# A change to a kernel

A Trainium2 kernel in raw Bass. Each change is traced through the code before it is run; then its result is given, and at the end why.

## The inputs

From the reference program:

~~~python
kernel_name = 'mk_macaron_d1_jaxref_r8_69a2a2'
_drawn_inputs = setup_inputs
def setup_inputs(seed: int=0):
    np.random.seed(seed)
    _w = jnp.asarray
    def _L0_attn_setup():
        import jax, jax.numpy as jnp
        import numpy as np
        COSINE_SIM_SCALE = 8.0
        LN_EPS = 1e-05
        HEADS = 8
        def _l2norm(t, eps=1e-12):
            return t * jax.lax.rsqrt(jnp.sum(t * t, axis=-1, keepdims=True) + eps)
        key = jax.random.key(seed)
        k1, k2, k3 = jax.random.split(key, 3)
        b, n, dim = (2, 256, 128)
        inner = 64
        return {'x': jax.random.normal(k1, (b, n, dim), dtype=jnp.float32), 'ln_w': jnp.ones((dim,), dtype=jnp.float32), 'ln_b': jnp.zeros((dim,), dtype=jnp.float32), 'w_qkv': jax.random.normal(k2, (dim, 3 * inner), dtype=jnp.float32) * 0.02, 'w_out': jax.random.normal(k3, (inner, dim), dtype=jnp.float32) * 0.02}
    _L0_attn_in = _L0_attn_setup()
    def _L0_ffn_setup():
        import jax, jax.numpy as jnp
        import numpy as np
        TEMPERATURE = 0.5
        CAPACITY_FACTOR = 1.25
        TOP_K = 1
        key = jax.random.key(seed)
        ks = jax.random.split(key, 5)
        B, S, D, H, E = (4, 256, 128, 256, 8)
        s = 0.02
        return {'x': jax.random.normal(ks[0], (B, S, D), jnp.float32), 'gate_w': jax.random.normal(ks[1], (E, D), jnp.float32) * s, 'gate_b': jnp.zeros((E,), jnp.float32), 'rms_w': jnp.ones((E,), jnp.float32), 'w1': jax.random.normal(ks[2], (E, D, H), jnp.float32) * s, 'b1': jnp.zeros((E, H), jnp.float32), 'w2': jax.random.normal(ks[3], (E, H, D), jnp.float32) * s, 'b2': jnp.zeros((E, D), jnp.float32)}
    _L0_ffn_in = _L0_ffn_setup()
    _d = {'L0_attn_x': _L0_attn_in['x'], 'L0_attn_ln_w': _L0_attn_in['ln_w'], 'L0_attn_ln_b': _L0_attn_in['ln_b'], 'L0_attn_w_qkv': _L0_attn_in['w_qkv'], 'L0_attn_w_out': _L0_attn_in['w_out'], 'L0_ffn_gate_w': _L0_ffn_in['gate_w'], 'L0_ffn_gate_b': _L0_ffn_in['gate_b'], 'L0_ffn_rms_w': _L0_ffn_in['rms_w'], 'L0_ffn_w1': _L0_ffn_in['w1'], 'L0_ffn_b1': _L0_ffn_in['b1'], 'L0_ffn_w2': _L0_ffn_in['w2'], 'L0_ffn_b2': _L0_ffn_in['b2']}
    _x0 = _d['L0_attn_x']
    _d['L0_attn_x'] = jax.random.normal(jax.random.fold_in(jax.random.key(seed), 1), (2, 1024, 128), dtype=_x0.dtype)
    del _x0
    return _d
def setup_inputs(seed=0):
    import zlib
    import numpy as np
    out = dict(_drawn_inputs(seed))
    spreads = {'L0_attn_ln_w': (1.0, 0.6),
     'L0_attn_ln_b': (0.0, 0.8),
     'L0_ffn_gate_b': (0.0, 0.8),
     'L0_ffn_rms_w': (1.0, 0.6),
     'L0_ffn_b1': (0.0, 0.1),
     'L0_ffn_b2': (0.0, 0.1)}
    factors = {'L0_attn_w_qkv': 4.813, 'L0_attn_w_out': 4.617, 'L0_ffn_gate_w': 8.0}
    for name, (base, spread) in spreads.items():
        noise = np.random.default_rng([zlib.crc32(name.encode()), seed]).standard_normal(out[name].shape)
        drawn = base * np.exp(spread * noise) if base else spread * noise
        out[name] = jnp.asarray(drawn.astype(out[name].dtype))
    for name, factor in factors.items():
        out[name] = (out[name] * factor).astype(out[name].dtype)
    return out
~~~

## The kernel

This version passes the check below. Parts that the changes do not touch are left out, as marked.

~~~python
from contextlib import ExitStack
import concourse.bass as bass
import numpy as np
from concourse import mybir
from concourse.alu_op_type import AluOpType as ALU
P = 128
BATCH, SEQ, DIM = 2, 1024, 128
TOKENS = BATCH * SEQ
TILES = TOKENS // P
GROUP_TILES = 4
GROUP = GROUP_TILES * P
GROUPS = TOKENS // GROUP
EXPERTS, HIDDEN = 8, 256
CHUNKS = EXPERTS * HIDDEN // P
WEIGHT_PARTS = 4
PART = CHUNKS * P // WEIGHT_PARTS
WARM_UP = 12
LAG = 3
RING = 4
# ... lines 20 to 35 left out
LAST = GROUPS - 1
# ... lines 37 to 52 left out
COL_B1, COL_LNW, COL_LNB, COL_GATE = 0, CHUNKS, CHUNKS + 1, CHUNKS + 2
SMALL = CHUNKS + 2 + EXPERTS
# ... lines 55 to 60 left out
def build(nc, x, ln_w, ln_b, w_qkv, w_out, gate_w, gate_b, rms_w, w1, b1, w2, b2, out):
# ... lines 62 to 68 left out
    with ctx:
# ... lines 70 to 73 left out
        x_sb = sb("x_sb", [P, TILES, DIM])
# ... lines 75 to 77 left out
        w_raw = sb("w_raw", [P, 2 * CHUNKS * P])
        w1_raw, w2_raw = w_raw[:, 0:CHUNKS * P], w_raw[:, CHUNKS * P:2 * CHUNKS * P]
        w1_hi = sb("w1_hi", [P, CHUNKS * P], f32r)
        w1_lo = sb("w1_lo", [P, CHUNKS * P], f32r)
        w2_hi = sb("w2_hi", [P, CHUNKS * P], f32r)
        w2_lo = sb("w2_lo", [P, CHUNKS * P], f32r)
        h = sb("h", [P, RING, GROUP])
        h_hi = sb("h_hi", [P, RING, GROUP], f32r)
        h_lo = sb("h_lo", [P, RING, GROUP], f32r)
# ... lines 87 to 147 left out
        gate_mm, gate_logits_done, gate_self, gate_rms_done, gate_shifted, gate_tanh_done, gate_ready = (
            sem(n) for n in ("gate_mm", "gate_logits_done", "gate_self", "gate_rms_done", "gate_shifted", "gate_tanh_done",
                             "gate_ready"))
        up_done, gelu_done, h_hi_done, split_done, down_done = (
            sem(n) for n in ("up_done", "gelu_done", "h_hi_done", "split_done", "down_done"))
        cols_zero = sem("cols_zero")
        y_evac, y_t, resid = sem("y_evac"), sem("y_t"), sem("resid")
        qkv_mm, qkv_copied, sq_done, seed_done, newton_done, qkn_done, hi16_done, stack_done, stack_t, qT_done, kT_done = (
            sem(n) for n in ("qkv_mm", "qkv_copied", "sq_done", "seed_done", "newton_done", "qkn_done", "hi16_done",
                             "stack_done", "stack_t", "qT_done", "kT_done"))
        scores_done, exp_done, mask_done, pv_done = (sem(n) for n in ("scores_done", "exp_done", "mask_done", "pv_done"))
        v_zero = sem("v_zero")
        o_copied, rden_done, o_scaled_done, o_ready = sem("o_copied"), sem("rden_done"), sem("o_scaled_done"), sem("o_ready")
        o_zero = sem("o_zero")
        job_filled, job_emptied = sem("job_filled"), sem("job_emptied")
        units = [(b, qg, quad) for b in range(BATCH) for qg in range(Q_GROUPS) for quad in range(QUADS)]
        steps = []
        for u, (b, qg, quad) in enumerate(units):
            items = score_items(qg)
            for k, item in enumerate(items):
                for pair in range(2):
                    steps.append(dict(unit=u, b=b, qg=qg, quad=quad, pair=pair, item=item, first=(k == 0),
                                      last=(k == len(items) - 1), local=k,
                                      diagonal=any(kt >= GROUP_TILES * qg for kt, *_ in item)))
        masks_until, n_masks = [], 0
        for st in steps:
            n_masks += len(st["item"]) if st["diagonal"] else 0
            masks_until.append(n_masks)
        quad_steps = len(steps) // 2
        quads_until_unit = [max(i for i, st in enumerate(steps) if st["unit"] == u) // 2 + 1 for u in range(len(units))]
        last_quad = [n - 1 for n in quads_until_unit]
        halves = ((0, 1), (2, 3))
        SEED_OPS = 4
        pairs = len(units) // QUADS
        first_of_pair = [0] + [quads_until_unit[QUADS * i - 1] for i in range(1, pairs)]
        q1, q2, q3 = first_of_pair[1:]
        jobs = [(q1, "ln", LAST), (q1 + 1, "project", (0, 0)), (q1 + 2, "project", (0, 1)),
                (q1 + 5, "qkv", 0), (q1 + 6, "qkv", 1), (q1 + 7, "q_stack", LAST - 1), (q1 + 8, "k_stack", LAST - 1),
                (q1 + 12, "q_stack", LAST), (q2 + 1, "k_stack", LAST),
                (q2 + 4, "project", (1, 0)), (q2 + 5, "project", (1, 1)),
                (q3 + 1, "project", (2, 0)), (q3 + 2, "project", (2, 1)), (q3 + 5, "ffn_ln", 0),
                (quad_steps, "project", (pairs - 1, None))]
        assert len({at for at, *_ in jobs}) == len(jobs)
        job_number = {(kind, arg): n for n, (_, kind, arg) in enumerate(jobs)}
        def score_set(s):
            return s % 2 if s < 4 else (s - 2) % S_SETS
        def set_reader(s):
            return s - 2 if s in (2, 3) else None if s == 4 or s < 2 else s - S_SETS
        def output_bank(pair):
            return 7 - pair % 2
        def job_bank(n):
            at = jobs[n][0]
            return 13 - output_bank(steps[2 * min(at, quad_steps - 1)]["unit"] // QUADS)
        def pair_of_job(n):
            return steps[2 * min(jobs[n][0], quad_steps - 1)]["unit"] // QUADS
        def v_part(quad):
            return slice(SPREAD * quad, SPREAD * quad + HEAD_DIM)
        def v_of(tiles, quad):
            return v_ones[:, tiles, 4 * quad:4 * quad + 4, v_part(quad)]
# ... lines 207 to 225 stand in the diff
            return AT_ZERO if (layer, g) == (0, 0) else AT_LAST if (layer, g) == (0, LAST) else AT_THIRD if (layer, g) == (0, 2) else AT_FIRST if (layer, g) == (1, 0) else AT
        def v_columns(qkv, quad):
            at = 2 * INNER + INNER // QUADS * quad
            return qkv[:, :, at:at + INNER // QUADS].rearrange("p t (h d) -> p t h d", h=4)
        def zero_fill(eng, tiles, done):
            eng.memset(v_ones[:, tiles, 0:4, HEAD_DIM + 1:ROW], 0.0).then_inc(done, 1)
            eng.memset(v_ones[:, tiles, 4:8, 0:SPREAD], 0.0).then_inc(done, 1)
            eng.memset(v_ones[:, tiles, 4:8, SPREAD + HEAD_DIM + 1:ROW], 0.0).then_inc(done, 1)
        def qkv_banks(p):
            return (BANK_LN, BANK_QT) if p == LAST - 1 else (BANK_QT, BANK_KT)
        def stack_words(stack):
            return stack[:, :, :].rearrange("p h r -> p (h r)").bitcast(f32)
        def newton_steps(p):
            return 3 if p >= LAST - 1 else 4
        def newton_until(p):
            return 3 * sum(newton_steps(i) for i in range(p + 1))
        def inverse_lengths(eng, p, rounds=range(3)):
            eng.wait_ge(seed_done, SEED_OPS * p + SEED_OPS)
            for step in rounds:
                done = newton_until(p - 1) + newton_steps(p) * step
                if done:
                    eng.wait_ge(newton_done, done)
                eng.tensor_tensor(newton[:, :, :], rnorm[:, :, :], rnorm[:, :, :], ALU.mult).then_inc(newton_done, 1)
                eng.wait_ge(newton_done, done + 1)
                eng.tensor_tensor(newton[:, :, :], newton[:, :, :], ss[:, :, :], ALU.mult).then_inc(newton_done, 1)
                eng.wait_ge(newton_done, done + 2)
                if newton_steps(p) == 3:
                    eng.scalar_tensor_tensor(rnorm[:, :, :], newton[:, :, :], 1.5, rnorm[:, :, :], ALU.subtract,
                                             ALU.mult).then_inc(newton_done, 1)
                else:
                    eng.tensor_scalar(newton[:, :, :], newton[:, :, :], 1.0, -1.5, ALU.mult, ALU.add).then_inc(newton_done, 1)
                    eng.wait_ge(newton_done, done + 3)
                    eng.tensor_tensor(rnorm[:, :, :], rnorm[:, :, :], newton[:, :, :], ALU.mult).then_inc(newton_done, 1)
        def low_features(eng, g):
            part = ds(g * GROUP, GROUP)
            eng.tensor_tensor(xT_lo[:, part], xf[:, FFN, :], xT_hi[:, part].bitcast(f32), ALU.subtract).then_inc(xT_ready, 1)
        def unit_vectors(eng, p):
            if p < LAST:
                eng.wait_ge(qkv_copied, p + 1)
            else:
                eng.wait_ge(job_emptied, job_number["qkv", 1] + 1)
            if p:
                eng.wait_ge(stack_done, 2 * p)
            eng.wait_ge(newton_done, newton_until(p))
            for which in range(2):
                eng.tensor_tensor(
                    qkn[:, which, :, :].rearrange("p (t h) d -> p t h d", t=GROUP_TILES),
                    qk_raw[:, :, INNER * which:INNER * which + INNER].rearrange("p t (h d) -> p t h d", h=HEADS),
                    rnorm[:, :, HEADS * which:HEADS * which + HEADS].unsqueeze(3)
                    .to_broadcast([P, GROUP_TILES, HEADS, HEAD_DIM]), ALU.mult).then_inc(qkn_done, 1)
        def high_parts():
            return ((q_stack[:, :, 0:2 * HEAD_DIM].rearrange("p h (a d) -> p h a d", a=2), 0),
# ... lines 278 to 280 left out
        def low_parts(eng, p):
            eng.wait_ge(hi16_done, 2 * p + 2)
            for stack, which, at in ((q_stack, 0, 2 * HEAD_DIM), (k_stack, 1, HEAD_DIM)):
                eng.tensor_tensor(stack[:, :, at:at + HEAD_DIM], qkn[:, which, :, :], stack[:, :, 0:HEAD_DIM],
# ... lines 285 to 287 left out
        def _(sp):
# ... lines 289 to 299 left out
            sp.dma_start(small[0:CHUNKS, :], b1.rearrange("e (c p) -> (e c) p", p=P)).then_inc(small_in, 16)
            sp.dma_start(small[CHUNKS:CHUNKS + 1, :], ln_w.unsqueeze(0)).then_inc(small_in, 16)
            sp.dma_start(small[CHUNKS + 1:CHUNKS + 2, :], ln_b.unsqueeze(0)).then_inc(small_in, 16)
            sp.dma_start(small[CHUNKS + 2:SMALL, :], gate_w).then_inc(small_in, 16)
# ... lines 304 to 320 left out
            for g in range(GROUPS):
                for tiles in (halves if g == LAST else (range(GROUP_TILES),)):
                    t0, t1 = 4 * g + tiles[0], 4 * g + tiles[-1] + 1
                    sp.wait_ge(resid, GROUP_TILES * GROUPS + t1)
# ... lines 325 to 327 left out
        def _(pe):
# ... lines 329 to 340 left out
            def gate_product(F):
                pe.wait_ge(xf_done[FFN], F + 1)
                pe.wait_ge(gate_logits_done, F)
                if isinstance(F, int) and F == 0:
# ... lines 345 to 350 left out
            def up(layer, F, c, g):
                n = CHUNKS * F + c
                if not (isinstance(n, int) and n < RING):
                    pe.wait_ge(gelu_done, n - RING + 1)
                bank = ps[:, BANK_H + c % RING, :]
                w = slice(P * c, P * c + P)
                cols_g = ds(g * GROUP, GROUP)
                starts = isinstance(n, int) and n < CHUNKS and c % 4 == 0
                if c == 0:
                    if layer == 1 and isinstance(g, int) and g == 0:
# ... lines 361 to 372 left out
            def down(layer, F, c):
                starts = isinstance(F, int) and F == 0 and c % 4 == 0
                w = slice(P * c, P * c + P)
                y = ps[:, BANK_Y, :]
                if vector_rounds(layer, c, F):
                    pe.wait_ge(h_hi_done, rounded_until(layer, F, c))
                else:
                    pe.wait_ge(gelu_done, CHUNKS * F + c + 1)
                if starts:
                    pe.wait_ge(w2_hi_ready, c // 4 + 1)
                pe.matmul(y, w2_hi[:, w], h_hi[:, c % RING, :], start=(c == 0), stop=False)
                if starts:
                    pe.wait_ge(w2_ready, c // 4 + 1)
                pe.matmul(y, w2_lo[:, w], h_hi[:, c % RING, :], start=False, stop=False)
                pe.wait_ge(split_done, CHUNKS * F + c + 1)
                pe.matmul(y, w2_hi[:, w], h_lo[:, c % RING, :], start=False, stop=(c == CHUNKS - 1)).then_inc(down_done, 1)
# ... lines 389 to 399 left out
            def ffn_group(layer, g):
                F = GROUPS * layer + g
                last = isinstance(g, int) and g == LAST
                first = isinstance(g, int) and g == 0
                operands = layer == 0
                at = schedule(layer, g)
                for c in range(CHUNKS):
                    if c:
                        down(layer, F, c)
                    if c + LAG < CHUNKS:
                        up(layer, F, c + LAG, g)
                    elif not last:
                        up(layer, F + 1, c + LAG - CHUNKS, g + 1)
# ... lines 413 to 428 left out
                    if c == at["ln_transpose"] and not last:
                        if layer or not first:
                            pe.wait_ge(resid, GROUP_TILES * F)
                        ln_transpose(FFN, F + 1, max(g - 1, 0) if layer == 0 else LAST)
                    if operands and g >= 1 and c == at["att_transpose"]:
                        pe.wait_ge(resid, GROUP_TILES * F)
# ... lines 435 to 437 left out
                    if operands and last and c == at["first_scores"]:
                        pe.wait_ge(qT_done, 1)
                        pe.wait_ge(kT_done, 1)
                        pe.wait_ge(gelu_done, CHUNKS * GROUPS - 2)
                        scores(0)
                    if operands and last and c >= at["att_qkv"]:
                        if c == at["att_qkv"]:
                            pe.wait_ge(gelu_done, CHUNKS * GROUPS)
# ... lines 446 to 490 left out
            def pv(k):
# ... lines 492 to 495 left out
                opens, closes = st["first"] and st["quad"] == 0, st["last"] and st["quad"] == QUADS - 1
                if opens and pair == 0:
                    pe.wait_ge(kT_done, LAST - 1)
                if opens and pair == 1:
                    pe.wait_ge(resid, GROUP_TILES * GROUPS)
# ... lines 501 to 513 left out
            def fill(n):
# ... lines 515 to 524 left out
                elif kind in ("ln", "ffn_ln"):
# ... lines 526 to 529 left out
                elif kind == "qkv":
# ... lines 531 to 533 left out
                elif kind == "project":
# ... lines 535 to 539 left out
            def keep_busy(times):
                for _ in range(times):
                    pe.matmul(ps[:, BANK_H + RING - 1, 0:P], ones[:, :], ones[:, :], start=True, stop=True)
# ... lines 543 to 554 left out
            for c in range(LAG):
# ... lines 556 to 560 left out
            for k in range(quad_steps + PV_LAG):
# ... lines 562 to 579 left out
                if k >= PV_LAG:
                    if k == quad_steps + PV_LAG - 1:
                        for c in range(LAG):
# ... lines 583 to 597 left out
        def _(act):
# ... lines 599 to 617 left out
            def copy_qkv(p):
# ... lines 619 to 624 left out
                for half, qkv in qkv_halves(p):
                    for quad in range(QUADS):
                        last = nc.scalar.activation(v_of(slice(4 * p + 2 * half, 4 * p + 2 * half + 2), quad),
                                                    v_columns(qkv, quad), ACT.Copy)
                last.then_inc(qkv_copied, 1)
# ... lines 630 to 643 left out
            def gelu(layer, F, c):
                n = CHUNKS * F + c
                act.wait_ge(up_done, n + 1)
                slot = c % RING
                bias = cols[:, COL_B1 + c:COL_B1 + c + 1]
                if not (isinstance(n, int) and n < RING):
                    act.wait_ge(split_done, n - RING + 1)
                    act.wait_ge(down_done, n - RING + 1)
                first = nc.scalar.activation(h[:, slot, :], ps[:, BANK_H + slot, :], ACT.Gelu, bias=bias)
                if not vector_rounds(layer, c, F):
                    nc.scalar.activation(h_hi[:, slot, :], ps[:, BANK_H + slot, :], ACT.Gelu, bias=bias).then_inc(gelu_done, 1)
                else:
                    first.then_inc(gelu_done, 1)
# ... lines 657 to 664 left out
            def evacuate_y(F):
                act.wait_ge(down_done, CHUNKS * F + CHUNKS)
                if not (isinstance(F, int) and F == 0):
                    act.wait_ge(y_t, F)
                at_end = isinstance(F, int) and F == 2 * GROUPS - 1
# ... lines 670 to 673 left out
            def ffn_group(layer, g):
                F = GROUPS * layer + g
                last = isinstance(g, int) and g == GROUPS - 1
                first = isinstance(g, int) and g == 0
                operands = layer == 0
                at = schedule(layer, g)
                for c in range(CHUNKS):
                    if layer == 0 and first and c in (2, 5):
                        weight_hi(2 + c // 5)
                    if operands and last and c == CHUNKS - LAG:
                        nc.scalar.activation(table_use[:, 1:2], ones[:, 0:1], ACT.Exp)
                        exp_scores(0)
                    if operands and last and c == CHUNKS - LAG + 1:
                        exp_scores(1)
                        exp_scores(2)
                    if c == CHUNKS - 1:
                        evacuate_y(F)
                    if c + LAG < CHUNKS:
                        gelu(layer, F, c + LAG)
                    elif not last:
                        gelu(layer, F + 1, c + LAG - CHUNKS)
                    if operands and g >= 2:
# ... lines 696 to 701 left out
                        if c == at["k_copy"] and not last:
# ... lines 703 to 705 left out
                    if c == at["ln_copy"] and not last:
# ... lines 707 to 733 left out
            for c in range(LAG):
# ... lines 735 to 737 left out
        def _(dve):
# ... lines 739 to 742 left out
                    dve.bn_stats(bn_part[:, kind, i, :], x_tile(g, i)).then_inc(bn_done[kind], 1)
            def wait_stats(kind, n):
                dve.wait_ge(bn_done[kind], GROUP_TILES * n + GROUP_TILES)
                dve.wait_ge(rstd_done[kind], n)
            def aggregate(kind, tiles=range(GROUP_TILES)):
                for i in tiles:
                    dve.bn_aggr(mean_var[:, kind, i, :], bn_part[:, kind, i, :]).then_inc(mv_done[kind], 1)
            def normalise(kind, n, g, tiles=range(GROUP_TILES), jobs_before=0):
                dve.wait_ge(rstd_done[kind], n + 1)
                dve.wait_ge(ln_t[kind], n - jobs_before)
                for i in tiles:
                    dve.tensor_scalar(xn[:, kind, i, :], x_tile(g, i), mean_var[:, kind, i, 0:1], rstd[:, kind, i:i + 1],
                                      ALU.subtract, ALU.mult).then_inc(xn_done[kind], 1)
            def per_tile(v):
                return v.unsqueeze(2).to_broadcast([P, GROUP_TILES, EXPERTS])
            def per_expert(v):
                return v.unsqueeze(1).to_broadcast([P, GROUP_TILES, EXPERTS])
            def gate_logits(F):
                dve.wait_ge(gate_mm, F + 1)
                dve.transpose(gate_rows[:, :, :].rearrange("p t r -> p (t r)"),
                              ps[:, BANK_GATE, 0:GROUP_TILES * ROW]).then_inc(gate_logits_done, 1)
                dve.wait_ge(gate_logits_done, F + 1)
                dve.tensor_tensor(logits[:, :, :], gate_rows[:, :, 0:EXPERTS], per_expert(gate_b_row[:, :]), ALU.add).then_inc(gate_self, 1)
                dve.wait_ge(gate_self, 7 * F + 1)
                dve.tensor_tensor(gate_tmp[:, :, :], logits[:, :, :], logits[:, :, :], ALU.mult).then_inc(gate_self, 1)
                dve.wait_ge(gate_self, 7 * F + 2)
                dve.tensor_reduce(gate_ms[:, :], gate_tmp[:, :, :], AX.X, ALU.add).then_inc(gate_self, 1)
                dve.wait_ge(gate_self, 7 * F + 3)
                dve.tensor_scalar(gate_ms[:, :], gate_ms[:, :], 1.0 / EXPERTS, RMS_EPS, ALU.mult, ALU.add).then_inc(gate_self, 1)
            def gate_shift(F):
                dve.wait_ge(gate_rms_done, F + 1)
                dve.tensor_tensor(gate_tmp[:, :, :], logits[:, :, :], per_tile(gate_rms[:, :]), ALU.mult).then_inc(gate_self, 1)
                dve.wait_ge(gate_self, 7 * F + 5)
                dve.tensor_tensor(logits[:, :, :], gate_tmp[:, :, :], per_expert(rms_w_row[:, :]), ALU.mult).then_inc(gate_self, 1)
                dve.wait_ge(gate_self, 7 * F + 6)
                dve.tensor_reduce(gate_max[:, :], logits[:, :, :], AX.X, ALU.max).then_inc(gate_self, 1)
                dve.wait_ge(gate_self, 7 * F + 7)
                dve.tensor_tensor(gate_tmp[:, :, :], logits[:, :, :], per_tile(gate_max[:, :]), ALU.subtract).then_inc(gate_shifted, 1)
            def gate_weight(F):
                dve.wait_ge(gate_tanh_done, F + 1)
                dve.tensor_scalar(gate_tanh[:, :, :], gate_tanh[:, :, :], 1.0, None, ALU.add).then_inc(gate_ready, 1)
                dve.wait_ge(gate_ready, 5 * F + 1)
                dve.reciprocal(logits[:, :, :], gate_tanh[:, :, :]).then_inc(gate_ready, 1)
                dve.wait_ge(gate_ready, 5 * F + 2)
                dve.tensor_reduce(gate_sum[:, :], logits[:, :, :], AX.X, ALU.add).then_inc(gate_ready, 1)
                dve.wait_ge(gate_ready, 5 * F + 3)
                dve.tensor_scalar(gate_sum[:, :], gate_sum[:, :], 4e-6, 2.0 - 2e-6 * EXPERTS, ALU.mult, ALU.add).then_inc(gate_ready, 1)
                dve.wait_ge(gate_ready, 5 * F + 4)
                dve.reciprocal(gate_half[:, :], gate_sum[:, :]).then_inc(gate_ready, 1)
            def split(layer, F, c):
                n = CHUNKS * F + c
                slot = c % RING
                dve.wait_ge(gelu_done, n + 1)
# ... lines 796 to 802 stand in the diff
            def residual(F, g, tiles=range(GROUP_TILES), bank=BANK_YT, transposed=1):
                dve.wait_ge(y_t, F + transposed)
                dve.wait_ge(gate_ready, 5 * F + 5)
                for i in tiles:
                    xi = x_tile(g, i)
                    dve.scalar_tensor_tensor(xi, ps[:, bank, P * i:P * i + P], gate_half[:, i:i + 1], xi,
                                             ALU.mult, ALU.add).then_inc(resid, 1)
            def square_sums(p):
                dve.wait_ge(sq_done, 2 * p + 2)
                if p:
                    dve.wait_ge(newton_done, newton_until(p - 1))
                dve.tensor_reduce(ss[:, :, :].rearrange("p t h -> p (t h)"),
                                  sq[:, :, :].rearrange("p t (h d) -> p (t h) d", d=HEAD_DIM), AX.X, ALU.add).then_inc(seed_done, 1)
            def guesses(p):
                done = SEED_OPS * p
                dve.wait_ge(seed_done, done + 1)
                dve.tensor_scalar(ss[:, :, :], ss[:, :, :], L2_EPS, 0.5, ALU.add, ALU.mult).then_inc(seed_done, 1)
                dve.wait_ge(seed_done, done + 2)
                dve.tensor_scalar(seed[:, :, :], ss[:, :, :].bitcast(mybir.dt.int32), 1, None,
                                  ALU.arith_shift_right).then_inc(seed_done, 1)
                dve.wait_ge(seed_done, done + 3)
                if p:
                    dve.wait_ge(qkn_done, 2 * p)
                dve.tensor_scalar(rnorm[:, :, :].bitcast(mybir.dt.int32), seed[:, :, :], -1.0, float(0x5F3759DF - (1 << 22)),
                                  ALU.mult, ALU.add).then_inc(seed_done, 1)
            def copy_k(p):
                dve.wait_ge(stack_t, p + 1)
                dve.tensor_copy(kT[:, :, GROUP * p:GROUP * p + GROUP],
                                ps[:, BANK_KT, :].bitcast(f16).rearrange("p (a q) -> p a q", a=QUADS)).then_inc(kT_done, 1)
            def copy_qkv(p):
                dve.wait_ge(qkv_mm, p + 1)
                dve.wait_ge(qkn_done, 2 * p)
                halves_qkv = [ps[:, bank, 0:384].rearrange("p (t c) -> p t c", t=2) for bank in qkv_banks(p)]
                for half, qkv in enumerate(halves_qkv):
                    dve.tensor_copy(qk_raw[:, 2 * half:2 * half + 2, :], qkv[:, :, 0:2 * INNER])
                for half, qkv in enumerate(halves_qkv):
                    for quad in range(QUADS):
                        last = dve.tensor_copy(v_of(slice(4 * p + 2 * half, 4 * p + 2 * half + 2), quad), v_columns(qkv, quad))
                last.then_inc(qkv_copied, 1)
            def own_squares(p):
                if p == LAST:
                    dve.wait_ge(job_emptied, job_number["qkv", 1] + 1)
                else:
                    dve.wait_ge(qkv_copied, p + 1)
                dve.tensor_tensor(sq[:, :, :], qk_raw[:, :, :], qk_raw[:, :, :], ALU.mult).then_inc(sq_done, 2)
            def stacks(p):
                dve.wait_ge(qkn_done, 2 * p + 2)
                if p == LAST:
                    dve.wait_ge(job_filled, job_number["k_stack", p - 1] + 1)
                else:
                    dve.wait_ge(stack_t, p)
                for dst, which in high_parts():
                    dve.tensor_copy(dst, twice(which)).then_inc(hi16_done, 1)
                low_parts(dve, p)
            def copy_q(p):
                dve.wait_ge(stack_t, p + 1)
                dve.tensor_copy(qT[:, :, GROUP * p:GROUP * p + GROUP],
                                ps[:, BANK_QT, :].bitcast(f16).rearrange("p (a q) -> p a q", a=QUADS)).then_inc(qT_done, 1)
            def ffn_group(layer, g):
                F = GROUPS * layer + g
                last = isinstance(g, int) and g == LAST
                first = isinstance(g, int) and g == 0
                operands = layer == 0
                at = schedule(layer, g)
                second, third = (layer == 0 and g == i for i in (1, 2))
                for c in range(CHUNKS):
                    if c == at["ln_aggregate"] and not last and not third:
                        wait_stats(FFN, F + 1)
                    if c + LAG < CHUNKS:
                        split(layer, F, c + LAG)
                    elif not last:
                        split(layer, F + 1, c + LAG - CHUNKS)
                    if layer == 0 and first:
                        if c in (0, 3, 6):
                            down_weight_low(1 + c // 3)
                        if c in (1, 5):
                            weight_parts(2 + c // 5)
                    if second and c in at["next_stats"]:
                        dve.wait_ge(x_in[g + 2], 16)
                        stats(FFN, g + 2, halves[at["next_stats"].index(c)])
                    if second and c == at["next_aggregate"]:
                        wait_stats(FFN, F + 2)
                        aggregate(FFN)
                    if not last and not third:
                        if c == at["ln_stats"][0]:
                            if layer == 0:
                                dve.wait_ge(x_in[g + 1], 16)
                            stats(FFN, g + 1, halves[0])
                        if c == at["ln_stats"][1]:
                            stats(FFN, g + 1, halves[1])
                        if c == at["ln_aggregate"]:
                            aggregate(FFN)
                    if not last:
                        for half in range(2):
                            if c == at["ln_normalise"][half]:
                                normalise(FFN, F + 1, g + 1, halves[half], jobs_before=layer)
                    for half in range(2):
                        if c == at["residual"][half] and not first:
                            residual(F - 1, g - 1, halves[half])
# ... lines 902 to 907 stand in the diff
                            aggregate(ATT)
                        for half in range(2):
                            if c == at["att_normalise"][half]:
                                normalise(ATT, g - 1, g - 1, halves[half])
                    if operands and g >= 2:
                        if c == at["qk_sums"]:
                            square_sums(g - 2)
                        if c == at["qk_guesses"]:
                            guesses(g - 2)
                        if c == at["q_copy"]:
                            copy_q(g - 2)
                    if operands and last and c == CHUNKS - 1:
                        copy_k(g - 2)
                        copy_qkv(g - 1)
                        own_squares(g - 1)
                        square_sums(g - 1)
                        guesses(g - 1)
                    if layer == 1 and first:
                        if c == 0:
                            output(pairs - 1)
                        if c == 3:
                            empty(len(jobs) - 1)
                        if c == 4:
                            dve.wait_ge(job_emptied, len(jobs))
                    if c == at["ln_low"] and not last:
                        dve.wait_ge(hi_done, F + 2 - layer)
                        low_features(dve, g + 1)
                    if c == at["gate_logits"]:
                        if layer == 0 and g == 0:
                            dve.wait_ge(rows_in, 32)
                        gate_logits(F)
                    if c == at["gate_shift"]:
                        gate_shift(F)
                    if c == at["gate_weight"]:
                        gate_weight(F)
            def first_stats(F):
                stats(FFN, 0, range(GROUP_TILES))
                wait_stats(FFN, F)
                aggregate(FFN)
            def first_halves():
                for half, landed in enumerate((x_in_first, x_in[0])):
                    dve.wait_ge(landed, 16)
                    stats(FFN, 0, halves[half])
                    dve.wait_ge(bn_done[FFN], 2 * half + 2)
                    aggregate(FFN, halves[half])
            def weight_high(k):
                part = slice(PART * k, PART * k + PART)
                dve.wait_ge(w1_in[k], 16)
                dve.tensor_copy(w1_hi[:, part], w1_raw[:, part]).then_inc(w1_hi_ready, 1)
            def weight_low(k):
                part = slice(PART * k, PART * k + PART)
                dve.wait_ge(w1_hi_ready, k + 1)
                dve.tensor_tensor(w1_lo[:, part], w1_raw[:, part], w1_hi[:, part].bitcast(f32),
# ... lines 961 to 987 left out
            def empty(n):
# ... lines 989 to 994 left out
                elif kind == "k_stack":
                    dve.tensor_copy(kT[:, :, GROUP * arg:GROUP * arg + GROUP], bank.bitcast(f16).rearrange("p (a q) -> p a q", a=QUADS)).then_inc(job_emptied, 1)
                elif kind == "ln":
# ... lines 998 to 1000 left out
                elif kind == "qkv":
# ... lines 1002 to 1005 left out
                    for quad in range(QUADS):
                        last = dve.tensor_copy(v_of(slice(t0, t0 + 2), quad), v_columns(qkv, quad))
                    last.then_inc(job_emptied, 1)
                elif kind == "ffn_ln":
# ... lines 1010 to 1013 left out
                elif kind == "project":
# ... lines 1015 to 1039 left out
            for c in range(LAG):
# ... lines 1041 to 1043 left out
            dve.wait_ge(resid, GROUP_TILES * GROUPS)
# ... lines 1045 to 1047 left out
            inverse_lengths(dve, LAST - 1)
            normalise(ATT, LAST, LAST)
            for n, (at, kind, arg) in enumerate(jobs[:-1]):
                if n == 0 or pair_of_job(n) != pair_of_job(n - 1):
                    output(pair_of_job(n) - 1)
                if kind == "ffn_ln":
                    normalise(FFN, GROUPS, 0)
                empty(n)
                if kind == "ln":
                    unit_vectors(dve, LAST - 1)
                if (kind, arg) == ("project", (0, 1)):
                    stacks(LAST - 1)
                    dve.wait_ge(job_emptied, n + 1)
                    first_stats(GROUPS)
                if (kind, arg) == ("qkv", 1):
                    own_squares(LAST)
                    square_sums(LAST)
                if (kind, arg) == ("q_stack", LAST - 1):
                    guesses(LAST)
                if (kind, arg) == ("k_stack", LAST - 1):
                    inverse_lengths(dve, LAST)
                    unit_vectors(dve, LAST)
                    stacks(LAST)
                if kind == "ffn_ln":
                    dve.wait_ge(job_emptied, n + 1)
                    low_features(dve, 0)
            dve.wait_ge(job_emptied, len(jobs) - 1)
            for c in range(LAG):
                split(1, GROUPS, c)
            ffn_groups(nc.vector, 1, lambda g: ffn_group(1, g))
            residual(2 * GROUPS - 1, LAST, halves[0])
            residual(2 * GROUPS - 1, LAST, halves[1], BANK_YT_LAST, transposed=2)
        @block.gpsimd
        def _(pool):
            def power(dst, src):
                return pool.tensor_tensor(dst, src, neg_half[:, 0:1].to_broadcast([P, GROUP_TILES]), ALU.pow)
            def add_eps(kind, src):
                pool.tensor_tensor(var_eps[:, kind, :], src, ln_eps[:, 0:1].to_broadcast([P, GROUP_TILES]),
                                   ALU.add).then_inc(var_done[kind], 1)
            def ln_once(n):
                pool.wait_ge(mv_done[FFN], GROUP_TILES * n + GROUP_TILES)
                add_eps(FFN, mean_var[:, FFN, :, 1])
                pool.wait_ge(var_done[FFN], n + 1)
                pool.wait_ge(xn_done[FFN], GROUP_TILES * n)
                power(rstd[:, FFN, :], var_eps[:, FFN, :]).then_inc(rstd_done[FFN], 1)
            def ln_twice(n):
                pool.wait_ge(mv_done[ATT], GROUP_TILES * n + GROUP_TILES)
                pool.tensor_scalar(var_eps[:, ATT, :], mean_var[:, ATT, :, 1], 1.0 + LN_EPS, LN_EPS * LN_EPS,
                                   ALU.mult, ALU.add).then_inc(var_done[ATT], 1)
                pool.wait_ge(var_done[ATT], n + 1)
                pool.wait_ge(xn_done[ATT], GROUP_TILES * n)
                power(rstd[:, ATT, :], var_eps[:, ATT, :]).then_inc(rstd_done[ATT], 1)
# ... lines 1100 to 1108 stand in the diff
                if layer == 0 and g >= 2:
                    inverse_lengths(pool, g - 2)
                    unit_vectors(pool, g - 2)
                    ln_twice(g - 1)
                if layer == 0 and g == LAST:
                    low_parts(pool, g - 2)
# ... lines 1115 to 1123 stand in the diff
            pool.wait_ge(const_self, 3)
            pool.affine_select(ident[:, :], ones[:, :], [[1, P]], ALU.is_equal, 0.0, base=0,
                               channel_multiplier=-1).then_inc(const_ready, 1)
            pool.memset(stack_words(q_stack), 0.0).then_inc(const_self, 1)
            pool.memset(stack_words(k_stack), 0.0).then_inc(const_self, 1)
            pool.memset(wout_sb[:, :], 0.0).then_inc(const_self, 1)
            for quad in range(QUADS):
                one = SPREAD * quad + HEAD_DIM
                pool.memset(v_ones[:, :, 4 * quad:4 * quad + 4, one:one + 1], 1.0).then_inc(const_self, 1)
            zero_fill(pool, slice(TILES // 2, TILES), const_self)
            pool.wait_ge(mv_done[FFN], 2)
            pool.tensor_tensor(var_eps[:, FFN, 0:2], mean_var[:, FFN, 0:2, 1], ln_eps[:, 0:1].to_broadcast([P, 2]),
                               ALU.add).then_inc(var_first, 1)
            pool.wait_ge(var_first, 1)
            pool.tensor_tensor(rstd[:, FFN, 0:2], var_eps[:, FFN, 0:2], neg_half[:, 0:1].to_broadcast([P, 2]),
                               ALU.pow).then_inc(rstd_first, 1)
            pool.wait_ge(mv_done[FFN], 4)
            pool.tensor_tensor(var_eps[:, FFN, 2:4], mean_var[:, FFN, 2:4, 1], ln_eps[:, 0:1].to_broadcast([P, 2]),
                               ALU.add).then_inc(var_done[FFN], 1)
            pool.wait_ge(var_done[FFN], 1)
            pool.tensor_tensor(rstd[:, FFN, 2:4], var_eps[:, FFN, 2:4], neg_half[:, 0:1].to_broadcast([P, 2]),
                               ALU.pow).then_inc(rstd_done[FFN], 1)
            pool.wait_ge(w2_hi_ready, 1)
# ... lines 1147 to 1152 stand in the diff
            for g in range(1, GROUPS):
                ffn_group(0, g)
            for s, st in enumerate(steps):
                if not st["diagonal"]:
                    continue
                pool.wait_ge(exp_done, s + 1)
                for _, _, _, at in st["item"]:
                    region = probs[:, s % P_SLOTS, :, at:at + P]
                    pool.affine_select(region, region, [[0, 2], [1, P]], ALU.is_ge, 0.0, base=0,
                                       channel_multiplier=-1).then_inc(mask_done, 1)
                if s == 5:
# ... lines 1164 to 1169 stand in the diff
def kernel(**inputs):
    import concourse.bacc as bacc
    from concourse.bass_utils import run_bass_kernel_spmd
    nc = bacc.Bacc("TRN2", target_bir_lowering=False, num_devices=1)
    arrays, args = {}, []
    for name in _INPUTS:
        a = np.ascontiguousarray(inputs[name])
        arrays[f"in_{name}"] = a
        args.append(nc.dram_tensor(f"in_{name}", a.shape, mybir.dt.from_np(a.dtype), kind="ExternalInput").ap())
    out = nc.dram_tensor("out_x", (BATCH, SEQ, DIM), mybir.dt.float32, kind="ExternalOutput").ap()
    build(nc, *args, out)
    return run_bass_kernel_spmd(nc, [arrays], core_ids=[0]).results[0]["out_x"]
~~~

## The check

Each version is built for the chip and then run in the instruction-level simulator with its race detector on. The run must end, and the outputs must be finite and agree with the reference within bounds. A version can fail by a data race, a semaphore race, a deadlock, NaN or inf, wrong values, a read of memory that it has not written, or a refusal by the build. The simulator fills memory that was never written with NaN and refuses most reads of bytes that still belong to an earlier tile.

## Change 1, to the kernel above

~~~diff
--- before.py
+++ after.py
@@ -207,19 +207,15 @@
         def vector_rounds(layer, c, F):
             ends = isinstance(F, int) and F == 2 * GROUPS - 1 and c == CHUNKS - 1
             return c in VECTOR_ROUNDS[layer] and not ends
+        def pool_rounds(layer, g):
+            return layer == 1 or (isinstance(g, int) and g < 2)
         def rounded_until(layer, F, c):
             first, second = (len(chunks) for chunks in VECTOR_ROUNDS)
             here = sum(i <= c for i in VECTOR_ROUNDS[layer])
             return first * F + here if layer == 0 else second * F + (first - second) * GROUPS + here
         def ffn_groups(eng, layer, group):
-            group(0)
-            if layer == 0:
-                for g in range(1, GROUPS - 1):
-                    group(g)
-            else:
-                with eng.Fori(1, GROUPS - 1) as g:
-                    group(g)
-            group(GROUPS - 1)
+            for g in range(GROUPS):
+                group(g)
         def schedule(layer, g):
             if not isinstance(g, int):
                 return AT
@@ -796,7 +792,8 @@
                 if not (isinstance(n, int) and n < RING):
                     dve.wait_ge(down_done, n - RING + 1)
                 if vector_rounds(layer, c, F):
-                    dve.tensor_copy(h_hi[:, slot, :], h[:, slot, :]).then_inc(h_hi_done, 1)
+                    if not pool_rounds(layer, F):
+                        dve.tensor_copy(h_hi[:, slot, :], h[:, slot, :]).then_inc(h_hi_done, 1)
                     dve.wait_ge(h_hi_done, rounded_until(layer, F, c))
                 dve.tensor_tensor(h_lo[:, slot, :], h[:, slot, :], h_hi[:, slot, :].bitcast(f32),
                                   ALU.subtract).then_inc(split_done, 1)
@@ -902,6 +899,7 @@
                     if operands and g >= 1:
                         for half in range(2):
                             if c == at["att_stats"][half]:
+                                dve.wait_ge(resid, GROUP_TILES * g)
                                 stats(ATT, g - 1, halves[half])
                         if c == at["att_aggregate"]:
                             wait_stats(ATT, g - 1)
@@ -1100,9 +1098,35 @@
             def gate_root(F):
                 pool.wait_ge(gate_self, 7 * F + 4)
                 power(gate_rms[:, :], gate_ms[:, :]).then_inc(gate_rms_done, 1)
+            def round_high(layer, F, c):
+                n = CHUNKS * F + c
+                if not vector_rounds(layer, c, F):
+                    return
+                pool.wait_ge(gelu_done, n + 1)
+                if not (isinstance(n, int) and n < RING):
+                    pool.wait_ge(down_done, n - RING + 1)
+                pool.tensor_copy(h_hi[:, c % RING, :], h[:, c % RING, :]).then_inc(h_hi_done, 1)
+            def rounding_group(layer, F, g, last):
+                next_dve = layer == 0 and g == 1
+                for c in range(CHUNKS):
+                    if c + LAG < CHUNKS:
+                        round_high(layer, F, c + LAG)
+                    elif not last and not next_dve:
+                        round_high(layer, F + 1, c + LAG - CHUNKS)
+                    if c == 4 and not last:
+                        ln_once(F + 1)
+                    if c == 7:
+                        gate_root(F)
+                    if c == 8 and next_dve:
+                        ln_twice(0)
+                if next_dve:
+                    ln_once(F + 2)
             def ffn_group(layer, g):
                 F = GROUPS * layer + g
                 last = isinstance(g, int) and g == LAST
+                if pool_rounds(layer, g):
+                    rounding_group(layer, F, g, last)
+                    return
                 third = layer == 0 and g == 2
                 if not last and not third:
                     ln_once(F + 1)
@@ -1115,9 +1139,6 @@
                 gate_root(F)
                 if third:
                     low_parts(pool, g - 2)
-                if layer == 0 and g == 1:
-                    ln_twice(g - 1)
-                    ln_once(F + 2)
             pool.memset(ones[:, :], 1.0).then_inc(const_self, 1)
             pool.memset(neg_half[:, :], -0.5).then_inc(const_self, 1)
             pool.memset(ln_eps[:, :], LN_EPS).then_inc(const_self, 1)
@@ -1147,6 +1168,8 @@
             pool.wait_ge(xn_done[FFN], GROUP_TILES)
             pool.tensor_tensor(w2_lo[:, 0:PART], w2_raw[:, 0:PART], w2_hi[:, 0:PART].bitcast(f32),
                                ALU.subtract).then_inc(w2_ready, 1)
+            for c in range(LAG):
+                round_high(0, 0, c)
             ffn_group(0, 0)
             pool.wait_ge(const_ready, 1)
             pool.tensor_copy(ident16[:, :], ident[:, :]).then_inc(const_ready, 1)
@@ -1164,6 +1187,8 @@
                     ln_twice(LAST)
                 if s == 2 * last_quad[3] + 1:
                     ln_once(GROUPS)
+            for c in range(LAG):
+                round_high(1, GROUPS, c)
             ffn_groups(nc.gpsimd, 1, lambda g: ffn_group(1, g))
 _INPUTS = ["L0_attn_x", "L0_attn_ln_w", "L0_attn_ln_b", "L0_attn_w_qkv", "L0_attn_w_out", "L0_ffn_gate_w", "L0_ffn_gate_b",
            "L0_ffn_rms_w", "L0_ffn_w1", "L0_ffn_b1", "L0_ffn_w2", "L0_ffn_b2"]
~~~

### Trace

1. The hunks in order.
 - `ffn_groups` becomes a plain unrolled loop, and `pool_rounds` is added: layer 1, or layer 0 with g < 2.
 - `split` skips its DVE copy into `h_hi` when `pool_rounds(layer, F)`, and keeps the wait on `h_hi_done`.
 - A DVE wait `resid >= GROUP_TILES * g` is placed before `stats(ATT, ...)`.
 - Pool gains `round_high` (reads `h`, writes `h_hi`, increments `h_hi_done`) and `rounding_group`.
 - `ln_twice(0)` and `ln_once(3)` move from the end of Pool's old g = 1 body into `rounding_group`.
 - Pool runs `round_high(0, 0, c)` and `round_high(1, GROUPS, c)` for c = 0..2 before groups (0,0) and (1,0).

2. Unrolling. Layer 1 now gets g = 1, 2 as integers. Does any `isinstance` test change meaning? `schedule(1, 1)` and `schedule(1, 2)` fall through the printed last line to `AT`, which is also the result for a symbolic g. F is 5 and 6, so `F == 0` and `F == 7` tests stay false. `n` is at least 80, so the `n < RING` and `n < CHUNKS` exceptions stay off. `last` and `first` stay false. Both middle groups keep their instructions, and the counts are now literals.

3. Legality of the Pool copy. `pool.tensor_copy(h_hi[...], h[...])` works SBUF to SBUF, fp32 into an f32r tensor. Pool already writes f32r in `w2_lo`. The Trainium skill's GPSIMD page bars that engine from PSUM and names `tensor_copy` as one of its operations; neither operand is in PSUM. Any rounding difference is carried by `h_lo = h - h_hi`.

4. Data order on one slot. For F = 1, c = 2: n = 18, slot 2. ACT's `gelu` waits for `split_done >= 15` and `down_done >= 15`, writes `h`, then raises `gelu_done` to 19. Pool waits for 19 and `down_done >= 15` before writing `h_hi`. PE's down for n = 14 had already read both `h_hi` and `h_lo`, after `split_done >= 15`, so DVE's read of the old `h_hi` is also past. DVE waits for the rounded count before subtracting. ACT can reuse `h` slot 2 for n = 22 only after `split_done >= 19`, which follows Pool's read through `h_hi_done`. For n < 4 there is no earlier owner. The slot is ordered both ways.

5. Do two engines incrementing `h_hi_done` make a semaphore race? Pool covers F = 0, 1; DVE covers F = 2, 3; Pool covers F = 4..7. Before its first F = 2 copy DVE has executed every split of F = 1, each rounded one waiting for Pool's count. Pool emits no F = 2 copy because `next_dve` suppresses it. For the second hand-over, Pool passes `ln_once(GROUPS)`, which waits for `mv_done[FFN] >= 20`. DVE raises that in `first_stats(GROUPS)`, after the layer 0 splits, whose own waits covered the DVE copies. Pool's layer 1 increments follow all DVE ones.
 The formula agrees: layer 1 gives `first*4 + second*(F-4) + here`. `ends` excludes only F = 7, c = 15, identically on PE, ACT, DVE and Pool.

6. Lost DVE ordering. The removed DVE copy and its wait used to confirm completion of earlier DVE work. The Trainium skill's Vector page warns that a same-engine read after write needs a semaphore. Which reads leaned on it? `residual(F-1)` writes `x_tile`, then `stats(ATT, g-1)` reads it; the new `resid` wait supplies that. Could that wait be for something DVE issues later? At g = 1 it needs 4, from both halves of `residual(0, 0)`. The code order places residual before ATT in one c, but `att_stats[0]` must not precede `residual[1]`; the `AT` tables are left out, so this is unproved.
 Other consumers carry explicit waits: `bn_done` before aggregation, `rstd_done` (through Pool's `mv_done` wait) before normalising, the `gate_self` and `gate_ready` chains, and `gate_ready >= 5F+5` before residual.

7. Can Pool's in-order queue deadlock against DVE? At c = 4 Pool has rounded through chunk 7, then `ln_once(F+1)` waits for DVE's aggregate. DVE in iteration a reaches `aggregate` after `split(a+3)`. For a ≤ 4 that needs at most chunk 7, already rounded. A larger a would close a cycle only if a chunk from 8 to a+3 is rounded. The value of `ln_aggregate` is not printed.
 At c = 7 Pool has rounded through 10, and `gate_root` needs `gate_logits` at iteration 7 or earlier by the same count. At c = 8 with g = 1, chunk 11 is rounded and `ln_twice(0)` needs `att_aggregate` at 8 or earlier. These limits rest on left-out tables; nothing printed exceeds them.

8. The opposite direction: can DVE wait for a Pool action that needs later DVE splits? `normalise` needs Pool's c = 4. Before that Pool needs chunk 7, whose gelu needs `split_done` through chunk 3; that split is issued in DVE iteration 0. `gate_shift` needs at most chunk 10 rounded, thus at most split 6, issued in iteration 3. The gate chain starts from PE's gate product; its position is also unprinted.
 At g = 1, `next_aggregate` waits for `rstd_done >= 3`, supplied by `ln_once(2)` at Pool c = 4. The final `ln_once(3)` waits for `mv_done >= 16` and `xn_done >= 12`, both from DVE group 1, which needs no later Pool rounding.

9. Start and restart. Pool reaches `round_high(0, 0, 0)` after waiting for `w2_hi_ready >= 1` and `xn_done >= 4`. DVE's first split of a rounded chunk now depends on these. Normalising for group 0 precedes PE's first `up`. The source of the first `w2_hi` part is left out; no printed line puts it behind a split.
 In the restart, Pool's last mask and `ln_once(GROUPS)` precede `round_high(1, GROUPS, c)`, which at c = 1 waits for `gelu_done >= 66`. PE emits those ups at its last loop trip, and DVE splits after its jobs; nothing in that loop waits for layer 1 rounding.

10. Weighing. Buffer order, semaphore counts and both owner changes close. The riskiest new access is Pool's write of `h_hi[:, c % RING, :]`, closed by `pool.wait_ge(down_done, n - RING + 1)`. The remaining exposure is a queue deadlock if an unseen schedule entry lies beyond the limits in steps 6 and 7. The hard-coded 4, 7 and 8 follow the chain order of the schedule, and no printed line contradicts them. The forecast is a pass.

Verdict before the run: it passes the check (chance of passing: 68 in 100).

### Result

The version passed the check. It also gave the right result on a Trainium2 chip.

## Why change 1 passed

A near version failed with a data race:

~~~text
RaceCondition: Single-core race (core 0)
READ(x_sb) without proper synchronization with prior op WRITE(x_sb) which is DVE instruction #86, but this READ is only synchronized with DVE instructions through #85.
[cut]
~~~

From that version to this one:

~~~diff
--- before.py
+++ after.py
@@ -900,4 +900,5 @@
                         for half in range(2):
                             if c == at["att_stats"][half]:
+                                dve.wait_ge(resid, GROUP_TILES * g)
                                 stats(ATT, g - 1, halves[half])
                         if c == at["att_aggregate"]:
~~~

The place where it could most easily have broken is `stats(ATT, g - 1, halves[half])`. Its `dve.bn_stats` reads `x_tile(g - 1, i)`, which `residual(F - 1, g - 1, ...)` has written earlier on the same engine, as `xi`, with `.then_inc(resid, 1)`. The line that keeps it right is `dve.wait_ge(resid, GROUP_TILES * g)`: in layer 0, groups 0 to g - 1 give 4 increments each, so the wait covers all of group g - 1's writes.

The near version differs by that line alone. Its message names a READ of `x_sb` against a WRITE by "DVE instruction #86", with the read synchronized "only ... through #85". Likely #86 is a `scalar_tensor_tensor` of `residual` and the read a `bn_stats`; the message does not name the reader.

In the old kernel the cover was likely indirect: DVE's own `tensor_copy(h_hi...)` incremented `h_hi_done`, and `split` waited for it at once. In layer 0 for g < 2 the change hands that increment to Pool, so the wait no longer tells DVE that its own latest work has finished; through `gelu_done` it reaches back only to an older split.

The trace in hindsight. Step 6 decided it: it saw that the removed DVE copy and wait had confirmed earlier DVE work, named `residual` to `stats(ATT, ...)` as the read that leaned on it, and gave the new wait as the cover. One detail of step 2 is false: group (1, 2) also passes F + 1 = 7 to `gelu`, `split` and `round_high`, so the test `F == 2 * GROUPS - 1` does become true there; those calls have c below 3, so `ends` stays false and the step's conclusion stands. Steps 6 and 7 rested on the schedule tables, which are left out, for the position of the residual halves, `ln_aggregate` and the gate chain; step 8 on the unprinted place of the gate product, and step 9 on the unprinted source of the first `w2_hi` part. The pass in the simulator and the right result on the chip settle those deadlock doubts for this schedule.

To carry over. When a copy and its semaphore increment move from one engine to another, look on the old engine for later reads of that engine's own writes that the old increment and wait had covered, and check that each is still covered by a wait or an explicit drain.
